# A change to a kernel

A Trainium2 kernel in raw Bass. Each change is traced through the code before it is run; then its result is given, and at the end why.

## The inputs

From the reference program:

~~~python
kernel_name = 'mk_lm_tower_d1_tok_ids1024_r4_e086c0'
~~~

The reference program's inputs, by name, type and shape:

~~~text
x: int32 [4, 2048]
L0_tok_emb_0: float32 [5000, 256]
L0_tok_proj_0: float32 [256, 256]
L0_tok_emb_1: float32 [5000, 64]
L0_tok_proj_1: float32 [256, 64]
L0_tok_emb_2: float32 [15000, 16]
L0_tok_proj_2: float32 [256, 16]
L0_tok_emb_3: float32 [7000, 4]
L0_tok_proj_3: float32 [256, 4]
L0_attn_Wq: float32 [256, 256]
L0_attn_Wk: float32 [256, 256]
L0_attn_Wv: float32 [256, 256]
L0_attn_Wo: float32 [256, 256]
L0_attn_fmq_w: float32 [32, 32]
L0_attn_fmq_b: float32 [32]
L0_attn_fmk_w: float32 [32, 32]
L0_attn_fmk_b: float32 [32]
L0_attn_rms_w: float32 [32]
L0_ffn_router_prob: float32 [4, 512, 4]
L0_ffn_norm_w: float32 [256]
L0_ffn_norm_b: float32 [256]
L0_ffn_q_w: float32 [256, 256]
L0_ffn_q_b: float32 [256]
L0_ffn_k_w: float32 [256, 256]
L0_ffn_k_b: float32 [256]
L0_ffn_v_w: float32 [256, 256]
L0_ffn_v_b: float32 [256]
L0_ffn_o_w: float32 [256, 256]
L0_ffn_o_b: float32 [256]
~~~

## The kernel

This version passes the check below. Parts that the changes do not touch are left out, as marked.

~~~python
import concourse.bass as bass
from concourse import mybir
from contextlib import ExitStack
import numpy as np
F32 = mybir.dt.float32
F32R = mybir.dt.float32r
I32 = mybir.dt.int32
ALU = mybir.AluOpType
ACT = mybir.ActivationFunctionType
AX = mybir.AxisListType
P = 128
B, T, D, H, E = 4, 2048, 256, 8, 4
DH = D // H
KD = D // P
NB = T // E
TB = NB // P
CUT = [0, 5000, 10000, 25000, 32000]
DE = [256, 64, 16, 4]
ECOL = [0, 256, 320, 336, 340]
TAIL = ECOL[4] - 256
EPS = 1e-5
QSCALE = float(2 * DH) ** -0.5
PAIRS = H // 2
NK = [2, 1, 1, 1]
MK = [[128, 128], [128], [64], [32]]
NKSUM = [0, 2, 3, 4, 5]
class Chain:
    def __init__(self, eng, sem, base=0):
        self.eng, self.sem, self.base, self.k = eng, sem, base, 0
    def link(self, ins):
        self.k += 1
        ins.then_inc(self.sem, 1)
        self.eng.wait_ge(self.sem, self.base + self.k)
def rsqrt(dve, chain, out, v, half):
    chain.link(dve.tensor_scalar(out.bitcast(I32), v.bitcast(I32), -0.5, float(0x5F3759DF),
# ... lines 36 to 40 left out
def split_product(pe, out, left, right, first, last):
    pe.matmul(out, left[0], right[0], start=first, stop=False)
    pe.matmul(out, left[0], right[1], start=False, stop=False)
    return pe.matmul(out, left[1], right[0], start=False, stop=last)
def token_stage(nc, a, scr):
    ctx = ExitStack()
    with ctx:
        def sb(name, shape, dt=F32):
            return ctx.enter_context(nc.sbuf_tensor(name, shape, dt))
        sems = {}
        def sem(name):
            if name not in sems:
                sems[name] = ctx.enter_context(nc.semaphore("s1_" + name))
            return sems[name]
        bank = [ctx.enter_context(nc.psum_tensor(f"tb{i}", [P, 512], F32)) for i in range(8)]
# ... lines 56 to 75 left out
        def index_block(dve, f, par):
            dve.tensor_copy(idx_blk[:, par, :, :], index[:, :, bass.ds(4 * f, 4)]).then_inc(sem("indexed"), 1)
        def gather(pool, par):
            for tile in range(TB):
                for i in range(4):
# ... lines 81 to 84 left out
        with ExitStack() as setup:
            def tmp(name, shape, dt=F32):
                return setup.enter_context(nc.sbuf_tensor(name, shape, dt))
# ... lines 88 to 102 left out
            LOADS = 20
            with nc.Block() as block:
# ... lines 105 to 114 left out
                def _(sp):
                    sp.dma_start(tokens[:, :], a["tokens"]).then_inc(sem("tokens_loaded"), 16)
                    loads = [(wq_rows[:, :, :], rows(a["Wq"])), (wk_rows[:, :, :], rows(a["Wk"])),
                             (wv_t[:, :, :], rows(a["Wv_t"])), (fq_t[:, :, :], rows(a["q_w_t"])),
                             (fk_t[:, :, :], rows(a["k_w_t"])), (fv_t[:, :, :], rows(a["v_w_t"])),
                             (wo_t[:, :, :], rows(a["Wo_t"])),
                             (proj_t[:, 0:2, :], rows(a["proj_0_t"])), (proj_t[0:64, 2, :], a["proj_1_t"]),
                             (proj_t[64:80, 2, :], a["proj_2_t"]), (proj_t[80:84, 2, :], a["proj_3_t"]),
                             (fv_b[:, :], a["v_b"].rearrange("(a n) -> a n", a=1).broadcast_to([P, D]))]
                    for dst, src in [(fq_b, "q_b"), (fk_b, "k_b"), (nw, "norm_w"), (nb, "norm_b")]:
                        loads += [(dst[:, k:k + 1], column(a[src][k * P:(k + 1) * P])) for k in range(KD)]
                    assert len(loads) == LOADS
                    for dst, src in loads:
                        sp.dma_start(dst, src).then_inc(sem("loaded"), 16)
                @block.gpsimd
                def _(pool):
                    pool.memset(ident[:, :], 0.0).then_inc(sem("const"), 1)
                    pool.memset(mask[:, :, :], 1.0).then_inc(sem("const"), 1)
                    pool.wait_ge(sem("const"), 2)
                    pool.affine_select(out=ident[:, :], in_=ident[:, :], compare_op=ALU.not_equal, fill=1.0,
                                       base=0, pattern=[[-1, P]], channel_multiplier=1).then_inc(sem("const"), 1)
                    pool.affine_select(out=mask[:, :, :], in_=mask[:, :, :], compare_op=ALU.is_ge, fill=0.0,
                                       base=0, pattern=[[0, 4], [1, P]], channel_multiplier=-1)\
                        .then_inc(sem("const"), 1)
                    pool.wait_ge(sem("indexed"), 1)
                    gather(pool, 0)
                @block.scalar
                def _(act):
                    act.wait_ge(sem("zeroed"), 2)
                    for j in range(4):
                        rows32 = slice(DH * j, DH * j + DH)
                        act.dma_start(fm_q[rows32, j, 0, :], a["fmq_w_t"]).then_inc(sem("fm_loaded"), 16)
                        act.dma_start(fm_k[rows32, j, 0, :], a["fmk_w_t"]).then_inc(sem("fm_loaded"), 16)
                    for j in range(4):
                        rows32 = slice(DH * j, DH * j + DH)
                        for dst, src in ((rms_col, "rms_w"), (bq_feat, "fmq_b"), (bk_feat, "fmk_b")):
                            act.dma_start(dst[rows32, :], column(a[src])).then_inc(sem("by_head_loaded"), 16)
                    act.wait_ge(sem("loaded"), LOADS * 16)
                    for n, (dst, src) in enumerate(loaded_splits):
                        if n == len(loaded_splits) - 1:
                            act.wait_ge(sem("wo_scaled"), 1)
                        act.copy(dst[0], src).then_inc(sem("rounded"), 1)
                    for k in range(KD):
                        act.wait_ge(sem("feat_w"), k + 1)
                        for dst, src in combined_splits[2 * k:2 * k + 2]:
                            act.copy(dst[0], src).then_inc(sem("rounded"), 1)
                @block.vector
                def _(dve):
                    c = Chain(dve, sem("setup_dve"))
                    dve.memset(fm_q[:, :, :, :], 0.0).then_inc(sem("zeroed"), 1)
                    dve.memset(fm_k[:, :, :, :], 0.0).then_inc(sem("zeroed"), 1)
                    dve.memset(state[:, :, :], 0.0).then_inc(sem("zeroed"), 1)
                    dve.wait_ge(sem("tokens_loaded"), 16)
                    for i in range(4):
                        dve.tensor_scalar(lower[:, i, :], tokens[:, :], float(CUT[i]), 0.0,
                                          ALU.subtract, ALU.max)
                        dve.tensor_scalar(above[:, i, :], tokens[:, :], float(CUT[i]), None, ALU.is_ge)
                        ins = dve.tensor_scalar(member[:, i, :], tokens[:, :], float(CUT[i + 1]), None,
                                                ALU.is_lt)
                    c.link(ins)
                    for i in range(4):
                        ins = dve.tensor_scalar(index[:, i, :], lower[:, i, :],
                                                float(CUT[i + 1] - CUT[i] - 1), None, ALU.min)
                    c.link(ins)
                    index_block(dve, 0, 0)
                    index_block(dve, 1, 1)
                    c.link(dve.tensor_tensor(member[:, :, :], member[:, :, :], above[:, :, :], ALU.mult))
                    dve.wait_ge(sem("fm_loaded"), 8 * 16)
                    for fm in (fm_q, fm_k):
                        dve.tensor_scalar(fm[:, :, 1, :], fm[:, :, 0, :], -1.0, None, ALU.mult)\
                            .then_inc(sem("negated"), 1)
                    dve.wait_ge(sem("by_head_loaded"), 12 * 16)
                    for b in (bq_feat, bk_feat):
                        for r in (DH, 3 * DH):
                            dve.tensor_scalar(b[r:r + DH, :], b[r:r + DH, :], -1.0, None, ALU.mult)
                    dve.wait_ge(sem("loaded"), LOADS * 16)
                    dve.tensor_scalar(wo_s[:, :, :], wo_t[:, :, :], rms_col[:, 0:1], QSCALE,
                                      ALU.mult, ALU.mult).then_inc(sem("wo_scaled"), 1)
                    dve.wait_ge(sem("wo_scaled"), 1)
                    for n, (dst, src) in enumerate(loaded_splits + combined_splits):
                        dve.wait_ge(sem("rounded"), n + 1)
                        dve.tensor_tensor(dst[1], src, dst[0].bitcast(F32), ALU.subtract)
                @block.tensor
                def _(pe):
                    pe.wait_ge(sem("negated"), 2)
                    pe.wait_ge(sem("loaded"), LOADS * 16)
                    for k in range(KD):
                        for j in range(KD):
                            pe.matmul(bank[2 * k][:, j * 256:j * 256 + 256], wq_rows[:, j, k * P:k * P + P],
                                      fm_q[:, :, :, :].rearrange("p a b c -> p (a b c)"), start=True, stop=True)
                            last = pe.matmul(bank[2 * k + 1][:, j * 256:j * 256 + 256],
                                             wk_rows[:, j, k * P:k * P + P],
                                             fm_k[:, :, :, :].rearrange("p a b c -> p (a b c)"),
                                             start=True, stop=True)
                        last.then_inc(sem("feat_w"), 1)
# ... lines 210 to 212 left out
        both = sb("both", [P, 3, TB])
# ... lines 214 to 239 left out
        hi = sb("hi", [P, 4, NB], F32R)
        lo = sb("lo", [P, 4, NB], F32R)
        v2 = sb("v2", [P, TB, D])
        BLOCKS = B * E
# ... lines 244 to 253 left out
        def place(t, u):
            return t + u // E, u % E
        def is_last(n):
            return isinstance(n, int) and n == BLOCKS - 1
        FRONT_LINKS, LINKS, OLD_LINKS, LAST_LINKS = 15, 50, 16, 35
        with nc.Block() as block:
            @block.gpsimd
            def _(pool):
                def residual(n):
                    pool.wait_ge(sem("x2_ready"), n + 1)
                    pool.tensor_tensor(resid[:, :, :], h1[:, :, :], x2[:, :, :], ALU.add)\
                        .then_inc(sem("resid_ready"), 1)
                def turn(n, t, u):
                    if not (isinstance(n, int) and n == 0):
                        residual(n - 1)
                    if not (isinstance(n, int) and n + 2 >= BLOCKS):
                        gather(pool, u % 2)
                gather(pool, 1)
                pool.wait_ge(sem("indexed"), 3)
                turns(turn)(pool)
                residual(BLOCKS - 1)
            @block.sync
            def _(sp):
                def turn(n, t, u):
                    b, e = place(t, u)
                    cols = slice(e * NB, e * NB + NB)
                    sp.wait_ge(sem("resid_ready"), n + 1)
                    sp.dma_start(scr["resid"][bass.ds(n, 1)].rearrange("a p t d -> (a p) t d"),
                                 resid[:, :, :]).then_inc(sem("resid_stored"), 16)
                    for j in range(4):
                        row = 4 * b + 2 * (j % 2) + j // 2
                        sp.wait_ge(sem("hi_ready"), 4 * n + j + 1)
                        sp.dma_start(scr["hi"][bass.ds(row, 1), :, cols].rearrange("a p c -> (a p) c"),
                                     hi[:, j, :].bitcast(F32)).then_inc(sem("hi_stored"), 16)
                        sp.wait_ge(sem("lo_ready"), 4 * n + j + 1)
                        sp.dma_start(scr["lo"][bass.ds(row, 1), :, cols].rearrange("a p c -> (a p) c"),
                                     lo[:, j, :].bitcast(F32)).then_inc(sem("lo_stored"), 16)
                    sp.wait_ge(sem("v2_ready"), n + 1)
                    for k in range(KD):
                        sp.dma_start(scr["v"][bass.ds(8 * b + 4 * k + e, 1)].rearrange("a p t d -> (a p) t d"),
                                     v2[:, :, k * P:k * P + P]).then_inc(sem("v2_stored"), 16)
                turns(turn)(sp)
                sp.wait_ge(sem("resid_stored"), 16 * 4 * B)
                sp.wait_ge(sem("hi_stored"), 64 * 4 * B)
                sp.wait_ge(sem("lo_stored"), 64 * 4 * B)
                sp.wait_ge(sem("v2_stored"), 32 * 4 * B)
            @block.tensor
            def _(pe):
# ... lines 302 to 322 left out
                def front_c(f):
# ... lines 324 to 327 left out
                    for k in range(KD):
# ... lines 329 to 331 left out
                        mm.then_inc(sem("x1_t_done"), 1)
                def front_d(f, part):
                    if part == "queries":
                        pe.wait_ge(sem("x1_t_ready"), f + 1)
# ... lines 336 to 453 left out
                def turn(n, t, u):
                    (b, e), (old_b, old_e) = place(t, u), place(t, u - 1)
                    old = not (isinstance(n, int) and n == 0)
                    new = not is_last(n)
                    chunk_scores(n, e, 0)
                    if new:
                        front_a(n + 1, (e + 1) % 2, False)
                    chunk_outputs(n, b, e, 0)
                    chunk_scores(n, e, 1)
                    chunk_tokens(n, 0)
                    if new:
                        front_b(n + 1)
                    chunk_outputs(n, b, e, 1)
                    chunk_scores(n, e, 2)
                    chunk_tokens(n, 1)
                    if old:
                        back_h(n - 1, old_e, new)
                    chunk_outputs(n, b, e, 2)
                    chunk_scores(n, e, 3)
                    chunk_tokens(n, 2)
                    if old:
                        back_i(n - 1, old_b, old_e, new)
                    if new:
                        front_c(n + 1)
                    chunk_outputs(n, b, e, 3)
                    if new:
                        front_d(n + 1, "queries")
                    chunk_tokens(n, 3)
                    if new:
                        front_d(n + 1, "keys")
                    back_f(n)
                    if new:
                        front_d(n + 1, "values")
                    back_g(n, b, e)
# ... lines 488 to 496 left out
            def _(act):
                def normalize(name, out, src, scale, shift):
                    for tile in range(TB):
                        ins = act.activation(out[:, tile, :], src[:, tile, :], ACT.Identity,
                                             scale=scale[:, tile:tile + 1], bias=shift[:, tile:tile + 1])
                    ins.then_inc(sem(name + "_ready"), 1)
                def make_x1(n, par):
                    act.wait_ge(sem("x1_stats"), n + 1)
                    normalize("x1", x1, h_sb[:, par], scale_1, shift_1)
                def make_x2(n):
                    act.wait_ge(sem("x2_stats"), n + 1)
                    normalize("x2", x2, h1, scale_2[:, 0], shift_2[:, 0])
                def make_xn(n):
                    normalize("xn", xn, h1, scale_2[:, 1], shift_2[:, 1])
                def front_a(f):
                    for k in range(3):
                        w = P if k < 2 else TAIL
                        act.wait_ge(sem("emb_t_done"), 3 * f + k + 1)
                        act.copy(emb_t[0][0:w, k, :], bank[k][0:w, :]).then_inc(sem("emb_t_rounded"), 1)
                def front_b(f, par):
                    for half in range(2):
                        act.wait_ge(sem("h_done"), 2 * f + half + 1)
                        act.mul(h_sb[:, par, 2 * half:2 * half + 2, :].rearrange("p a b -> p (a b)"),
                                bank[half][:, :], float(D) ** 0.5).then_inc(sem("h_ready"), 1)
                def front_c(f):
                    for k in range(KD):
                        act.wait_ge(sem("x1_t_done"), 2 * f + k + 1)
                        act.copy(x1_t[0][:, k, :], bank[k][:, :]).then_inc(sem("x1_t_rounded"), 1)
                def front_d(f, par, part):
                    for j in {"queries": range(PAIRS), "keys": range(PAIRS, 2 * PAIRS), "values": ()}[part]:
                        act.wait_ge(sem("y_done"), 8 * f + j + 1)
# ... lines 528 to 536 left out
                def keys(n, c):
                    act.wait_ge(sem("k_tok_done"), 4 * n + c + 1)
                    act.copy(k_tok[:, c % 2, :], bank[3][:, :]).then_inc(sem("k_tok_ready"), 1)
                def outputs(n, c):
                    act.wait_ge(sem("o_t_done"), 4 * n + c + 1)
                    act.copy(o_t[:, :], bank[6][:, 0:D]).then_inc(sem("o_t_ready"), 1)
                def by_token(n, c):
                    act.wait_ge(sem("o_done"), 4 * n + c + 1)
                    act.copy(o_sb[:, c, :], bank[6][:, D:2 * D]).then_inc(sem("o_ready"), 1)
                def back_f(n):
                    for k in range(KD):
                        act.wait_ge(sem("o_nt_done"), 2 * n + k + 1)
                        act.copy(o_nt[0][:, k, :], bank[4 + k][:, :]).then_inc(sem("o_nt_rounded"), 1)
# ... lines 550 to 565 left out
                def turn(n, t, u):
                    par = (u + 1) % 2
                    old = not (isinstance(n, int) and n == 0)
                    new = not is_last(n)
                    if new:
                        front_a(n + 1)
                    keys(n, 0)
                    outputs(n, 0)
                    keys(n, 1)
                    by_token(n, 0)
                    if new:
                        front_b(n + 1, par)
                    if old:
                        make_x2(n - 1)
                    outputs(n, 1)
                    keys(n, 2)
                    if old:
                        make_xn(n - 1)
                    by_token(n, 1)
                    if old:
                        back_h(n - 1, *place(t, u - 1))
                    outputs(n, 2)
                    keys(n, 3)
                    if new:
                        make_x1(n + 1, par)
                    by_token(n, 2)
                    if old:
                        back_i(n - 1)
                    if new:
                        front_c(n + 1)
                    outputs(n, 3)
                    if new:
                        front_d(n + 1, par, "queries")
                    by_token(n, 3)
                    if new:
                        front_d(n + 1, par, "keys")
                    back_f(n)
                    if new:
                        front_d(n + 1, par, "values")
# ... lines 605 to 614 left out
                back_i(BLOCKS - 1)
            @block.vector
            def _(dve):
                def moments(c, src):
# ... lines 619 to 659 left out
                def front_b(c, f, par):
                    dve.wait_ge(sem("h_ready"), 2 * f + 2)
                    layernorm(c, h_sb[:, par])
# ... lines 663 to 680 left out
                def squares(chain, n, c):
                    dve.wait_ge(sem("o_ready"), 4 * n + c + 1)
                    chain.link(dve.tensor_tensor(o_sq[:, :], o_sb[:, c, :], o_sb[:, c, :], ALU.mult))
                    chain.link(dve.tensor_reduce(ss[:, c * H:c * H + H],
                                                 o_sq[:, :].rearrange("p (h d) -> p h d", h=H), AX.X, ALU.add))
# ... lines 686 to 709 left out
                def back_g2(chain, n):
                    if not (isinstance(n, int) and n == 0):
                        dve.wait_ge(sem("resid_stored"), 16 * n)
                    two_layernorms(chain, h1)
                def back_h(b, e):
                    for k, m in enumerate(MK[e]):
                        dve.wait_ge(sem("xn_t_rounded"), 5 * b + NKSUM[e] + k + 1)
                        dve.tensor_tensor(xn_t[1][0:m, k, :], xn_f[0:m, k, :],
                                          xn_t[0][0:m, k, :].bitcast(F32), ALU.subtract)\
                            .then_inc(sem("xn_t_ready"), 1)
                def back_i(n):
# ... lines 721 to 723 left out
                    for j in range(4):
                        dve.wait_ge(sem("hi_ready"), 4 * n + j + 1)
                        b = fq_b if j < 2 else fk_b
                        dve.scalar_tensor_tensor(lo[:, j, :], bank[(j + 1) % 3][:, :],
                                                 b[:, j % 2:j % 2 + 1], hi[:, j, :].bitcast(F32),
                                                 ALU.add, ALU.subtract).then_inc(sem("lo_ready"), 1)
                    for half in range(2):
# ... lines 731 to 735 left out
                def turn(n, t, u):
                    (b, e), (old_b, old_e) = place(t, u), place(t, u - 1)
                    old = not (isinstance(n, int) and n == 0)
                    new = not is_last(n)
                    chain = Chain(dve, sem("dve_order"), FRONT_LINKS + (LINKS * n - OLD_LINKS if old else 0))
                    if old:
                        back_g(chain, n - 1, old_e % 2)
                    if e == 0:
                        dve.wait_ge(sem("attn_done"), 8 * n + 1)
                        dve.memset(state[:, :, :], 0.0).then_inc(sem("state_ready"), 1)
                        dve.wait_ge(sem("state_ready"), 17 * b + 1)
                    if not (isinstance(n, int) and n + 2 >= BLOCKS):
                        index_block(dve, n + 2, e % 2)
                    scores(n, e, 0)
                    if old:
                        back_g2(chain, n - 1)
                    if new:
                        front_a2(n + 1)
                    new_state(n, e, 0)
                    scores(n, e, 1)
                    squares(chain, n, 0)
                    new_state(n, e, 1)
                    scores(n, e, 2)
                    squares(chain, n, 1)
                    if new:
                        front_b(chain, n + 1, (e + 1) % 2)
                    if old:
                        back_h(old_b, old_e)
                    new_state(n, e, 2)
                    scores(n, e, 3)
                    squares(chain, n, 2)
                    if old:
                        back_i(n - 1)
                    if new:
                        front_c(n + 1)
                    new_state(n, e, 3)
                    if not (isinstance(n, int) and n + 2 >= BLOCKS):
                        front_a(n + 2, e % 2, 2 * t + u // 2 + 2)
                    squares(chain, n, 3)
                    rms(chain, n)
                    back_f(n)
                    assert not (old and new) or chain.k == LINKS, chain.k
                    assert old or chain.k == LINKS - OLD_LINKS, chain.k
                    assert new or chain.k == LAST_LINKS, chain.k
# ... lines 780 to 793 left out
def attention_stage(nc, a, scr, prefetch):
    KT = T // P
    QB = T // 512
    SCALE = float(D) ** -0.5
    RING = 8
    BY_PE = [9, 11, 12, 14, 15]
    BY_POOL = [k for k in range(KT) if k not in BY_PE]
    NADD = len(BY_POOL) - 1
    NMAX = KT * QB
    LEAD = 2
    SLOTS = 7
    TOTAL_AT, INVERT_AT, BACK_AT, OUT_AFTER = 3, 4, 6, 4
    ROWS = 3 * DH
    NEG = ROWS + 2
    second = [(b, 1, e) for b in range(B) for e in range(3)]
    tasks = []
    for b in range(B):
        tasks.append([(b, 0, e) for e in range(E)])
        tasks.append([(b, h, e) for h in (2, 3) for e in range(2)])
        tasks.append([(b, h, 0) for h in range(4, H)])
        if b:
            tasks.append(second[4 * b - 4:4 * b])
    assert sorted(x for task in tasks for x in task) == \
        sorted((b, h, e) for b in range(B) for e in range(E) for h in range(H >> e))
    TASKS = len(tasks)
    heads, load_of = [], []
    for g, task in enumerate(tasks):
        mine = sorted({(b, h) for b, h, e in task})
        load_of.append([len(heads) + mine.index((b, h)) for b, h, e in task])
        heads += [(g, b, h) for b, h in mine]
    slot_of = [[m % SLOTS for m in loads] for loads in load_of]
    round_of = [[m // SLOTS + 1 for m in loads] for loads in load_of]
    def max_units(g, kt):
        i = QB * (kt + LEAD)
        ahead = g + 1 + i // NMAX
        return [(ahead, i % NMAX + a) for a in range(QB)] if ahead < TASKS else []
    seq, seq_last = [], []
    for kt in range(KT):
        for j in range(QB):
            seq.append(("scores", kt, j))
# ... lines 834 to 837 left out
    NU = len(seq)
    assert NU == KT * QB + QB
    def last_in_bank(i):
        return max(p for p in range(NU) if p % 3 == i % 3)
    ctx = ExitStack()
    with ctx:
        def sb(name, shape, dt=F32):
            return ctx.enter_context(nc.sbuf_tensor(name, shape, dt))
        sems = {}
        def sem(name):
            if name not in sems:
                sems[name] = ctx.enter_context(nc.semaphore("s2_" + name))
            return sems[name]
        bank = [ctx.enter_context(nc.psum_tensor(f"ab{i}", [P, 512], F32)) for i in range(8)]
        max_bank, score_bank, out_bank, sum_bank = bank[0:3], bank[3:6], bank[6], bank[7]
        qs = [sb(f"qs{i}", [P, T], F32R) for i in range(3)]
        ks = [sb(f"ks{i}", [P, T], F32R) for i in range(SLOTS)]
        vs = [sb(f"vs{i}", [P, KT, DH]) for i in range(SLOTS)]
        probs = sb("probs", [P, RING, T])
        prob_sum = sb("prob_sum", [P, 2, T])
        ones = sb("ones", [P, DH])
        ident2 = sb("ident2", [P, P])
        part_max = sb("part_max", [P, 2, KT, QB])
        max_parts = sb("max_parts", [P, QB, 2])
        neg = sb("neg", [P, 2, 2, QB])
        neg_rows = sb("neg_rows", [8, QB, P], F32R)
        o_raw = sb("o_raw", [P, 512])
        sums_t = sb("sums_t", [P, 512])
        inv = sb("inv", [P, 512 // DH])
        inv_wide = sb("inv_wide", [P, 512 // DH, DH])
        inv_rows = sb("inv_rows", [P, 512])
        o_out = sb("o_out", [P, 512])
        with nc.Block() as block:
            @block.vector
            def _(dve):
                dve.memset(ones[:, :], 1.0)
                for k in ks:
                    dve.memset(k[ROWS:NEG, :].bitcast(F32), 1.0)
            @block.gpsimd
            def _(pool):
                pool.memset(ident2[:, :], 0.0).then_inc(sem("zero"), 1)
                pool.wait_ge(sem("zero"), 1)
                pool.affine_select(out=ident2[:, :], in_=ident2[:, :], compare_op=ALU.not_equal, fill=1.0,
                                   base=0, pattern=[[-1, P]], channel_multiplier=1)
        with nc.Block() as block:
            @block.sync
            def _(sp):
                def load_queries(g):
                    if g >= 3:
                        sp.wait_ge(sem("pv_done"), KT * (g - 2))
                    for j, (b, h, e) in enumerate(tasks[g]):
                        row, cols = 4 * b + 2 * (h // 4), slice(DH * (h % 4), DH * (h % 4) + DH)
                        for n, part in enumerate(("hi", "hi", "lo")):
                            sp.dma_start(qs[g % 3][DH * n:DH * n + DH, j * 512:j * 512 + 512].bitcast(F32),
                                         scr[part][row, cols, e * NB:e * NB + NB]).then_inc(sem(f"q_loaded{g % 3}"), 16)
                def load_head(m):
                    g, b, h = heads[m]
                    slot = m % SLOTS
                    if m >= SLOTS:
                        sp.wait_ge(sem("pv_done"), KT * (heads[m - SLOTS][0] + 1))
                    row, cols = 4 * b + 2 * (h // 4) + 1, slice(DH * (h % 4), DH * (h % 4) + DH)
                    for n, part in enumerate(("hi", "lo", "hi")):
                        sp.dma_start(ks[slot][DH * n:DH * n + DH, :].bitcast(F32), scr[part][row, cols, :])\
                            .then_inc(sem(f"k_loaded{slot}"), 16)
                    for e in range(E):
                        sp.dma_start(vs[slot][:, TB * e:TB * e + TB, :],
                                     scr["v"][8 * b + 4 * (h // 4) + e, :, :, cols]).then_inc(sem(f"v_loaded{slot}"), 16)
                def store(g):
                    sp.wait_ge(sem("out_ready"), g + 1)
                    for j, (b, h, e) in enumerate(tasks[g]):
                        sp.dma_start(scr["attn"][8 * b + 4 * (h // 4) + e, DH * (h % 4):DH * (h % 4) + DH, :],
                                     o_out[DH * j:DH * j + DH, :]).then_inc(sem("out_stored"), 16)
                def maxima(g, r):
                    sp.wait_ge(sem("unit_emptied"), r + 1 if g == 0 else
                               QB + NU * (g - 1) + seq.index(("maxima", r)) + 1)
                    sp.dma_start(qs[g % 3][ROWS:NEG, r * 512:r * 512 + 512].bitcast(F32),
                                 neg_rows[:, r, :].bitcast(F32))\
                        .then_inc(sem("rows_loaded" if r < QB - 1 else "last_rows_loaded"), 16)
                made = [0]
                def load_heads(goal, done):
                    while made[0] < len(heads) and heads[made[0]][0] <= goal and \
                            (made[0] < SLOTS or heads[made[0] - SLOTS][0] <= done):
                        load_head(made[0])
                        made[0] += 1
                def turn(g):
                    load_heads(g + 2, g - 1)
                    if g and g + 2 < TASKS:
                        load_queries(g + 2)
                    for r in range(QB):
                        if r == QB // 2 and g:
                            store(g - 1)
                        if g + 1 < TASKS:
                            maxima(g + 1, r)
                load_queries(0)
                load_heads(0, -1)
                load_queries(1)
                load_heads(1, -1)
                load_queries(2)
                load_heads(2, -1)
                for r in range(QB):
                    maxima(0, r)
                for g in range(TASKS):
                    turn(g)
                prefetch(sp)
                store(TASKS - 1)
                sp.wait_ge(sem("out_stored"), 16 * QB * TASKS)
            @block.tensor
            def _(pe):
                def max_unit(g, i):
                    if i == 0:
                        pe.wait_ge(sem(f"q_loaded{g % 3}"), 192 * (g // 3 + 1))
                    if i % KT == 0:
                        pe.wait_ge(sem(f"k_loaded{slot_of[g][i // KT]}"), 48 * round_of[g][i // KT])
                    if i >= 3:
                        pe.wait_ge(sem("max_reduced"), NMAX * g + i - 2)
                    elif g:
                        p = max(p for p in range(NMAX) if p % 3 == i)
                        pe.wait_ge(sem("max_reduced"), NMAX * (g - 1) + p + 1)
                    qt, j = i // QB, i % QB
                    pe.matmul(max_bank[i % 3][:, :], qs[g % 3][0:ROWS, qt * P:qt * P + P],
                              ks[slot_of[g][qt // QB]][0:ROWS, j * 512:j * 512 + 512], start=True, stop=True)\
                        .then_inc(sem("max_done"), 1)
                def maxima(g, r, out):
                    pe.wait_ge(sem("neg_ready"), QB * g + r + 1)
                    pe.transpose(out[0:8, 0:P], neg[:, r % 2].rearrange("p a q -> p (a q)"),
                                 ident2[:, :]).then_inc(sem("unit_done"), 1)
                def total(g):
                    pe.wait_ge(sem("pool_added"), NADD * (g + 1))
                    for j in range(QB):
                        mm = pe.matmul(sum_bank[DH * j:DH * j + DH, :], ones[:, :],
                                       prob_sum[:, g % 2, j * 512:j * 512 + 512], start=False, stop=True)
                    mm.then_inc(sem("sum_done"), 1)
                def sem_base(g):
                    return QB + NU * g
                def values(g, kt):
                    s = (seq_last if g == TASKS - 1 else seq).index(("scores", kt, QB - 1))
                    pe.wait_ge(sem("unit_emptied"), sem_base(g) + s + 1)
                    if kt == 0:
                        for slot, n in sorted(set(zip(slot_of[g], round_of[g]))):
                            pe.wait_ge(sem(f"v_loaded{slot}"), 64 * n)
                        if g:
                            pe.wait_ge(sem("o_copied"), g)
                    for j in range(QB):
                        mm = pe.matmul(out_bank[DH * j:DH * j + DH, :], vs[slot_of[g][j]][:, kt, :],
                                       probs[:, kt % RING, j * 512:j * 512 + 512],
                                       start=(kt == 0), stop=(kt == KT - 1))
                    mm.then_inc(sem("pv_done"), 1)
                def sums(g, kt):
                    if kt == BY_PE[0] and g:
                        pe.wait_ge(sem("sum_read"), g)
                    for j in range(QB):
                        mm = pe.matmul(sum_bank[DH * j:DH * j + DH, :], ones[:, :],
                                       probs[:, kt % RING, j * 512:j * 512 + 512],
                                       start=(kt == BY_PE[0]), stop=False)
                    mm.then_inc(sem("tile_summed"), 1)
                def turn(g):
                    order = seq_last if g == TASKS - 1 else seq
                    def through(unit):
                        i = order.index(unit)
                        if i >= 3:
                            pe.wait_ge(sem("unit_emptied"), sem_base(g) + i - 2)
                        elif g:
                            pe.wait_ge(sem("unit_emptied"), sem_base(g) - NU + last_in_bank(i) + 1)
                        return score_bank[i % 3]
                    for kt in range(KT):
                        made = max_units(g, kt)
                        for j in range(QB):
                            if kt == 0 and j == 0:
                                if g == 0:
                                    pe.wait_ge(sem("unit_emptied"), QB)
                                pe.wait_ge(sem("rows_loaded"), 48 * (g + 1))
                            if kt == 0 and j == QB - 1:
                                pe.wait_ge(sem("last_rows_loaded"), 16 * (g + 1))
                            out = through(("scores", kt, j))
                            pe.matmul(out[:, :], ks[slot_of[g][j]][0:NEG, kt * P:kt * P + P],
                                      qs[g % 3][0:NEG, j * 512:j * 512 + 512], start=True, stop=True)\
                                .then_inc(sem("unit_done"), 1)
                            i = order.index(("scores", kt, j)) + 1
                            if i < len(order) and order[i][0] == "maxima":
                                maxima(g + 1, order[i][1], through(order[i]))
                            if made:
                                max_unit(*made[j])
                        if kt >= 1:
                            values(g, kt - 1)
                            if kt - 1 in BY_PE:
                                sums(g, kt - 1)
                        elif g:
                            values(g - 1, KT - 1)
                            sums(g - 1, KT - 1)
                        if kt == TOTAL_AT and g:
                            total(g - 1)
                for i in range(NMAX + QB * LEAD):
                    max_unit(i // NMAX, i % NMAX)
                    if i % KT == QB - 1 and i > KT:
                        r = i // KT - 1
                        if r == QB - 1:
                            pe.wait_ge(sem("unit_emptied"), 1)
                        maxima(0, r, score_bank[(NU - QB + r) % 3])
                for g in range(TASKS):
                    turn(g)
                values(TASKS - 1, KT - 1)
                sums(TASKS - 1, KT - 1)
                total(TASKS - 1)
            @block.scalar
            def _(act):
                def maxima_rows(src, r, count):
                    act.wait_ge(sem("unit_done"), count)
                    act.copy(neg_rows[:, r, :], src[0:8, 0:P]).then_inc(sem("unit_emptied"), 1)
                def copy_out(g):
                    act.wait_ge(sem("pv_done"), KT * (g + 1))
                    act.copy(o_raw[:, :], out_bank[:, :]).then_inc(sem("o_copied"), 1)
                def spread(g):
                    act.wait_ge(sem("inv_ready"), g + 1)
                    act.copy(inv_wide[:, :, :], inv[:, :].unsqueeze(2).broadcast_to([P, 512 // DH, DH]))\
                        .then_inc(sem("inv_spread"), 1)
                def turn(g):
                    for i, unit in enumerate(seq_last if g == TASKS - 1 else seq):
                        if unit == ("scores", 1, 0) and g:
                            copy_out(g - 1)
                        if unit == ("scores", INVERT_AT + 1, 2) and g:
                            spread(g - 1)
                        count = QB + NU * g + i + 1
                        if unit[0] == "maxima":
                            maxima_rows(score_bank[i % 3], unit[1], count)
                            continue
                        kt, j = unit[1], unit[2]
                        old = (kt - RING) % KT
                        if j == 0 and old in BY_POOL:
                            adds = max(BY_POOL.index(old), 1)
                            if kt >= RING:
                                act.wait_ge(sem("pool_added"), NADD * g + adds)
                            elif g:
                                act.wait_ge(sem("pool_added"), NADD * (g - 1) + adds)
                        act.wait_ge(sem("unit_done"), count)
                        act.activation(probs[:, kt % RING, j * 512:j * 512 + 512], score_bank[i % 3][:, :],
                                       ACT.Exp, scale=SCALE).then_inc(sem("unit_emptied"), 1)
                    if g:
                        act.wait_ge(sem("out_ready"), g)
                for r in range(QB):
                    maxima_rows(score_bank[(NU - QB + r) % 3], r, r + 1)
                for g in range(TASKS):
                    turn(g)
                copy_out(TASKS - 1)
                spread(TASKS - 1)
            @block.gpsimd
            def _(pool):
                def normalise(g):
                    pool.wait_ge(sem("o_copied"), g + 1)
                    pool.wait_ge(sem("inv_back"), g + 1)
                    pool.tensor_tensor(o_out[:, :], o_raw[:, :], inv_rows[:, :], ALU.mult)\
                        .then_inc(sem("out_ready"), 1)
                def turn(g):
                    acc = prob_sum[:, g % 2, :]
                    for n in range(1, len(BY_POOL)):
                        kt = BY_POOL[n]
                        s = (seq_last if g == TASKS - 1 else seq).index(("scores", kt, QB - 1))
                        pool.wait_ge(sem("unit_emptied"), QB + NU * g + s + 1)
                        other = probs[:, BY_POOL[0] % RING, :] if n == 1 else acc
                        pool.tensor_tensor(acc, other, probs[:, kt % RING, :], ALU.add)\
                            .then_inc(sem("pool_added"), 1)
                        if n == OUT_AFTER and g:
                            normalise(g - 1)
                        pool.wait_ge(sem("pool_added"), NADD * g + n)
                    if g:
                        pool.wait_ge(sem("out_stored"), 16 * QB * g)
                for g in range(TASKS):
                    turn(g)
                normalise(TASKS - 1)
            @block.vector
            def _(dve):
                def reduce_unit(g, i):
                    qt, j = i // QB, i % QB
                    r = qt // QB
                    dve.wait_ge(sem("max_done"), NMAX * g + i + 1)
                    dve.tensor_reduce(part_max[:, r % 2, qt, j:j + 1], max_bank[i % 3][:, :], AX.X, ALU.max)\
                        .then_inc(sem("max_reduced"), 1)
                    if i % KT == KT - 1:
                        dve.wait_ge(sem("max_reduced"), NMAX * g + i + 1)
                        part = part_max[:, r % 2, QB * r:QB * r + QB, :]
                        whole, rounded = max_parts[:, :, 0], max_parts[:, :, 1].bitcast(F32R)
                        dve.tensor_reduce(neg[:, r % 2, 0, :].bitcast(F32R), part, AX.X, ALU.max, negate=True)
                        dve.tensor_reduce(whole, part, AX.X, ALU.max, negate=True).then_inc(sem("row_max"), 1)
                        dve.tensor_reduce(rounded, part, AX.X, ALU.max).then_inc(sem("row_max"), 1)
                        dve.wait_ge(sem("row_max"), 2 * (QB * g + r) + 2)
                        dve.tensor_reduce(neg[:, r % 2, 1, :], max_parts[:, :, :], AX.X, ALU.add)\
                            .then_inc(sem("neg_ready"), 1)
                def invert(g):
                    dve.wait_ge(sem("sum_done"), g + 1)
                    dve.transpose(sums_t[:, :], sum_bank[:, :]).then_inc(sem("sum_read"), 1)
                    dve.wait_ge(sem("sum_read"), g + 1)
                    dve.reciprocal(inv[:, :], sums_t[:, 0:512:DH]).then_inc(sem("inv_ready"), 1)
                def back(g):
                    dve.wait_ge(sem("inv_spread"), g + 1)
                    dve.transpose(inv_rows[:, :], inv_wide[:, :, :].rearrange("p a b -> p (a b)"))\
                        .then_inc(sem("inv_back"), 1)
                def turn(g):
                    for kt in range(KT):
                        for of, i in max_units(g, kt):
                            reduce_unit(of, i)
                        if kt == INVERT_AT and g:
                            invert(g - 1)
                        if kt == BACK_AT and g:
                            back(g - 1)
                    if g:
                        dve.wait_ge(sem("out_ready"), g)
                for i in range(NMAX + QB * LEAD):
                    reduce_unit(i // NMAX, i % NMAX)
                for g in range(TASKS):
                    turn(g)
                invert(TASKS - 1)
                back(TASKS - 1)
class OutputBuffers:
    def __init__(self, nc, ctx, a, scr):
        self.a, self.scr = a, scr
        self.w_t = ctx.enter_context(nc.sbuf_tensor("ow_t", [P, KD, D], F32))
        self.bias = ctx.enter_context(nc.sbuf_tensor("o_bias", [P, D], F32))
        self.res = [[ctx.enter_context(nc.sbuf_tensor(f"res0{e}", [P, TB, D], F32)) for e in range(E)]]
        self.weights = ctx.enter_context(nc.semaphore("s3_weights"))
        self.res_loaded = [[ctx.enter_context(nc.semaphore(f"s3_res_loaded{i}{e}")) for e in range(E)]
                           for i in range(2)]
    def load_residual(self, eng, b, i, e):
        eng.dma_start(self.res[i][e][:, :, :], self.scr["resid"][bass.ds(4 * b + e, 1)]
                      .rearrange("a p t d -> (a p) t d")).then_inc(self.res_loaded[i][e], 16)
    def prefetch(self, eng):
# ... lines 1162 to 1167 left out
def output_stage(nc, scr, out, early):
    ctx = ExitStack()
    with ctx:
        def sb(name, shape, dt=F32):
            return ctx.enter_context(nc.sbuf_tensor(name, shape, dt))
        sems = {}
        def sem(name):
            if name not in sems:
                sems[name] = ctx.enter_context(nc.semaphore("s3_" + name))
            return sems[name]
        bank = [ctx.enter_context(nc.psum_tensor(f"ob{i}", [P, 2, D], F32)) for i in range(8)]
        w_t, bias, res = early.w_t, early.bias, early.res
        res.append([sb(f"res1{e}", [P, TB, D]) for e in range(E)])
        attn = [[sb(f"attn{j}{e}", [P, NK[e], NB]) for e in range(E)] for j in range(2)]
        rows = out.rearrange("b (e t p) d -> (b e) p t d", e=E, p=P)
        with nc.Block() as block:
            @block.sync
            def _(sp):
                def load(b, j, e):
                    for k, m in enumerate(MK[e]):
                        sp.dma_start(attn[j][e][0:m, k, :], scr["attn"][bass.ds(8 * b + 4 * k + e, 1), 0:m, :]
                                     .rearrange("a d q -> (a d) q")).then_inc(sem(f"attn_loaded{j}{e}"), 16)
                for j in range(2):
                    for e in range(E):
                        load(j, j, e)
                        if j:
                            early.load_residual(sp, j, j, e)
                with sp.Fori(1, B // 2) as i:
                    for j in range(2):
                        for e in range(E):
                            sp.wait_ge(sem(f"stored{j}{e}"), 16 * i)
                            load(2 * i + j, j, e)
                            early.load_residual(sp, 2 * i + j, j, e)
            @block.scalar
            def _(act):
                with act.Fori(0, B // 2) as i:
                    for j in range(2):
                        for e in range(E):
                            n = 8 * i + 4 * j + e
                            act.wait_ge(sem("sum_ready"), n + 1)
                            act.dma_start(rows[bass.ds(n, 1)].rearrange("a p t d -> (a p) t d"),
                                          res[j][e][:, :, :]).then_inc(sem(f"stored{j}{e}"), 16)
                for j in range(2):
                    for e in range(E):
                        act.wait_ge(sem(f"stored{j}{e}"), 16 * B // 2)
            @block.tensor
            def _(pe):
                pe.wait_ge(early.weights, 32)
                def batch(i, j, first):
                    for e in range(E):
                        m = D >> e
                        pe.wait_ge(sem(f"attn_loaded{j}{e}"), 16 * NK[e] * (i + 1))
                        if not first:
                            pe.wait_ge(sem("sum_ready"), 8 * i + 4 * j + e - 3)
                        for tile in range(TB):
                            for k, mk in enumerate(MK[e]):
                                mm = pe.matmul(bank[2 * e + tile // 2][:, tile % 2, 0:m],
                                               attn[j][e][0:mk, k, tile * P:tile * P + P], w_t[0:mk, k, 0:m],
                                               start=(k == 0), stop=(k == NK[e] - 1))
                        mm.then_inc(sem("proj_done"), 1)
                batch(0, 0, True)
                batch(0, 1, False)
                with pe.Fori(1, B // 2) as i:
                    batch(i, 0, False)
                    batch(i, 1, False)
            @block.vector
            def _(dve):
                dve.wait_ge(early.weights, 32)
                with dve.Fori(0, B // 2) as i:
                    for j in range(2):
                        for e in range(E):
                            n, m = 8 * i + 4 * j + e, D >> e
                            dve.wait_ge(early.res_loaded[j][e], 16 * (i + 1))
                            dve.tensor_tensor(res[j][e][:, :, 0:m], res[j][e][:, :, 0:m],
                                              bias[:, 0:m].unsqueeze(1).broadcast_to([P, TB, m]), ALU.add)\
                                .then_inc(sem("biased"), 1)
                            dve.wait_ge(sem("biased"), n + 1)
                            dve.wait_ge(sem("proj_done"), n + 1)
                            for half in range(2):
                                x = res[j][e][:, 2 * half:2 * half + 2, 0:m]
                                ins = dve.tensor_tensor(x, bank[2 * e + half][:, :, 0:m], x, ALU.add)
                            ins.then_inc(sem("sum_ready"), 1)
def build(nc, a, out):
    def scratch(name, shape):
        return nc.dram_tensor(name, shape, F32, kind="Internal").ap()
    scr = {
        "hi": scratch("scr_hi", (B * 2 * 2, P, T)),
        "lo": scratch("scr_lo", (B * 2 * 2, P, T)),
        "v": scratch("scr_v", (B * 2 * E, P, TB, P)),
        "resid": scratch("scr_resid", (B * E, P, TB, D)),
        "attn": scratch("scr_attn", (B * 2 * E, P, NB)),
    }
    token_stage(nc, a, scr)
    with ExitStack() as ctx:
        early = OutputBuffers(nc, ctx, a, scr)
        attention_stage(nc, a, scr, early.prefetch)
        output_stage(nc, scr, out, early)
_ARRAYS = {
    "tokens": None,
# ... lines 1267 to 1276 left out
def kernel(**inputs):
    import concourse.bacc as _bacc
    from concourse.bass_utils import run_bass_kernel_spmd as _run
    nc = _bacc.Bacc("TRN2", target_bir_lowering=False, num_devices=1)
    arrays, aps = {}, {}
    for name, source in _ARRAYS.items():
# ... lines 1283 to 1290 left out
        aps[name] = nc.dram_tensor("in_" + name, x.shape, mybir.dt.from_np(x.dtype), kind="ExternalInput").ap()
    out = nc.dram_tensor("out_0", (B, T, D), F32, kind="ExternalOutput").ap()
# ... lines 1293 to 1296 left out
~~~

## The check

Each version is built for the chip and then run in the instruction-level simulator with its race detector on. The run must end, and the outputs must be finite and agree with the reference within bounds. A version can fail by a data race, a semaphore race, a deadlock, NaN or inf, wrong values, a read of memory that it has not written, or a refusal by the build. The simulator fills memory that was never written with NaN and refuses most reads of bytes that still belong to an earlier tile.

## Change 1, to the kernel above

~~~diff
--- before.py
+++ after.py
@@ -868,18 +868,6 @@
         inv_rows = sb("inv_rows", [P, 512])
         o_out = sb("o_out", [P, 512])
         with nc.Block() as block:
-            @block.vector
-            def _(dve):
-                dve.memset(ones[:, :], 1.0)
-                for k in ks:
-                    dve.memset(k[ROWS:NEG, :].bitcast(F32), 1.0)
-            @block.gpsimd
-            def _(pool):
-                pool.memset(ident2[:, :], 0.0).then_inc(sem("zero"), 1)
-                pool.wait_ge(sem("zero"), 1)
-                pool.affine_select(out=ident2[:, :], in_=ident2[:, :], compare_op=ALU.not_equal, fill=1.0,
-                                   base=0, pattern=[[-1, P]], channel_multiplier=1)
-        with nc.Block() as block:
             @block.sync
             def _(sp):
                 def load_queries(g):
@@ -928,7 +916,6 @@
                             store(g - 1)
                         if g + 1 < TASKS:
                             maxima(g + 1, r)
-                load_queries(0)
                 load_heads(0, -1)
                 load_queries(1)
                 load_heads(1, -1)
@@ -944,8 +931,10 @@
             @block.tensor
             def _(pe):
                 def max_unit(g, i):
-                    if i == 0:
-                        pe.wait_ge(sem(f"q_loaded{g % 3}"), 192 * (g // 3 + 1))
+                    if g == 0 and i % KT == 0:
+                        pe.wait_ge(sem(f"first_q_loaded{i // KT}"), 48)
+                    elif i == 0:
+                        pe.wait_ge(sem(f"q_loaded{g % 3}"), 192 * (g // 3 + (g % 3 > 0)))
                     if i % KT == 0:
                         pe.wait_ge(sem(f"k_loaded{slot_of[g][i // KT]}"), 48 * round_of[g][i // KT])
                     if i >= 3:
@@ -1026,6 +1015,7 @@
                             sums(g - 1, KT - 1)
                         if kt == TOTAL_AT and g:
                             total(g - 1)
+                pe.wait_ge(sem("ident_made"), 1)
                 for i in range(NMAX + QB * LEAD):
                     max_unit(i // NMAX, i % NMAX)
                     if i % KT == QB - 1 and i > KT:
@@ -1033,6 +1023,7 @@
                         if r == QB - 1:
                             pe.wait_ge(sem("unit_emptied"), 1)
                         maxima(0, r, score_bank[(NU - QB + r) % 3])
+                pe.wait_ge(sem("ones_made"), 1 + SLOTS)
                 for g in range(TASKS):
                     turn(g)
                 values(TASKS - 1, KT - 1)
@@ -1073,6 +1064,11 @@
                                        ACT.Exp, scale=SCALE).then_inc(sem("unit_emptied"), 1)
                     if g:
                         act.wait_ge(sem("out_ready"), g)
+                for j, (b, h, e) in enumerate(tasks[0]):
+                    row, cols = 4 * b + 2 * (h // 4), slice(DH * (h % 4), DH * (h % 4) + DH)
+                    for n, part in enumerate(("hi", "hi", "lo")):
+                        act.dma_start(qs[0][DH * n:DH * n + DH, j * 512:j * 512 + 512].bitcast(F32),
+                                      scr[part][row, cols, e * NB:e * NB + NB]).then_inc(sem(f"first_q_loaded{j}"), 16)
                 for r in range(QB):
                     maxima_rows(score_bank[(NU - QB + r) % 3], r, r + 1)
                 for g in range(TASKS):
@@ -1100,6 +1096,14 @@
                         pool.wait_ge(sem("pool_added"), NADD * g + n)
                     if g:
                         pool.wait_ge(sem("out_stored"), 16 * QB * g)
+                pool.memset(ident2[:, :], 0.0).then_inc(sem("zero"), 1)
+                pool.wait_ge(sem("zero"), 1)
+                pool.affine_select(out=ident2[:, :], in_=ident2[:, :], compare_op=ALU.not_equal, fill=1.0,
+                                   base=0, pattern=[[-1, P]], channel_multiplier=1).then_inc(sem("ident_made"), 1)
+                pool.wait_ge(sem("ident_made"), 1)
+                for i, rows in enumerate([ones[:, :]] + [k[ROWS:NEG, :].bitcast(F32) for k in ks]):
+                    pool.memset(rows, 1.0).then_inc(sem("ones_made"), 1)
+                    pool.wait_ge(sem("ones_made"), i + 1)
                 for g in range(TASKS):
                     turn(g)
                 normalise(TASKS - 1)
~~~

### Trace

1. The hunks, in order.
 - The first Block of `attention_stage` goes. DVE no longer fills `ones` and `ks[..][96:98]`, and Pool's build of `ident2` leaves that block, as does the block boundary itself.
 - SP's `load_queries(0)` goes.
 - PE's `max_unit` gets `first_q_loaded{i // KT}` ≥ 48 for task 0, and a new count on `q_loaded{g % 3}` for later tasks.
 - PE gets `wait_ge(sem("ident_made"), 1)` before the lead-in loop, and `wait_ge(sem("ones_made"), 1 + SLOTS)` before the turns.
 - ACT issues twelve DMAs into `qs[0]` rows 0..95 before `maxima_rows`.
 - Pool builds `ident2`, `ones` and the eight one-fills in the main block, before its turns.

2. Loading of task 0. `tasks[0]` is `[(0,0,0),(0,0,1),(0,0,2),(0,0,3)]`. ACT writes `qs[0][32n:32n+32, 512j:512j+512]` for n = 0..2 and j = 0..3, from "hi", "hi", "lo". These are the rows, columns and sources of the removed `load_queries(0)`. Each `first_q_loaded{j}` gets three DMAs of 16, so 48. The wait asks for the full total, so no partial completion of several DMAs can satisfy it.

3. Do the waits cover each column group before it is read? `KT`=16, `QB`=4, `NMAX`=64. `max_unit(0, i)` reads `qs[0][0:96, qt*128 ...]` with qt = i // 4.
 - i=0 waits on group 0 and reads columns 0..511 through i=15 (qt=3).
 - i=16 has qt=4, column 512, and waits on group 1.
 - i=32 waits on group 2.
 - i=48 has qt=12, column 1536, and waits on group 3; i=63 ends at column 2047.
 Every group is waited for at its first read. The later score matmuls of task 0 follow all four waits on the same PE stream.

4. Count for later tasks: `192 * (g // 3 + (g % 3 > 0))`.
 - g=1 and g=2 give 192, and one load of 12 DMAs gives 192.
 - g=3 gives 192. `q_loaded0` no longer receives task 0's load, so load 3 is its first.
 - g=4 gives 384, the second load on `q_loaded1`.
 - g=6 gives 384, the second on `q_loaded0`.
 - g=12 gives 768, from loads 3, 6, 9 and 12.
 - g=14, the last (12 tasks plus 3 from `second`, so `TASKS`=15), gives 960, from loads 2, 5, 8, 11 and 14.
 Every count agrees.

5. Could a later load raise the same semaphore before its wait passes? `load_queries(6)` waits for `pv_done` ≥ 64, meaning task 3's values are done. PE reaches those only after `max_unit(3, 0)` has passed at 192. No increment can mix in.

6. Overwrite of `qs[0]`. The second writer is SP's `load_queries(3)`, issued from turn 1 behind `pv_done` ≥ 16. The first writer is now another queue, so is write after write ordered? PE waited for all four `first_q_loaded` before its task 0 scores, and `values(0, 15)` raises `pv_done` to 16 after them. ACT's data landed before those PE waits passed, so the chain is ACT DMA, PE, SP. The reads of task 0 precede that increment on PE too, where matmuls complete in program order.

7. Rows 96..97 of `qs[0]`. SP's `maxima(0, r)` writes them behind `unit_emptied` ≥ r+1. ACT's loads touch rows 0..95 only, so these writers are disjoint. The first score matmul reads 98 rows: it waits for `unit_emptied` 4 and `rows_loaded` 48, and at j=3 for `last_rows_loaded` 16. Those waits are unchanged.

8. `ident2`. Pool does memset, `zero` ≥ 1, then `affine_select` with `ident_made` on completion. PE waits for 1 before its loop, and its first use is `maxima(0, 0)` at i=19 (19 % 16 = 3, 19 > 16). Later transposes come after it on PE. The in-place `affine_select` may read partitions of the memset only after the semaphore wait, which is present.

9. `ones` and the ks rows. The list has 1 + 7 = 8 entries, `SLOTS`=7, and PE waits for 8.
 - Before that wait PE runs only `max_unit` and `maxima`. `max_unit` reads `ks[..][0:ROWS]`, 96 rows, so rows 96..97 are untouched. `maxima` reads `neg` and `ident2`.
 - `sums`, `total` and the 98-row scores are all inside `turn` or after it, behind the wait.
 - Pool waits after each increment, so the increments are ordered and 8 can only mean all of them.

10. Do the new fills collide with SP's loads? `load_head` writes `ks[slot][0:96]` while Pool writes `ks[slot][96:98]`: different partitions. Later head loads also leave 96..97 alone, so the ones persist. Pool's operands are SBUF, start at partition 96, use 4-byte F32 and touch no PSUM. The bitcast matches the former DVE form, and a memset on Pool is an ordinary operation there.

11. Removed block boundary. The waits tied to it were only `zero`, kept within Pool, plus the implicit order of the three constant buffers, now carried by `ident_made` and `ones_made`. Does any other engine depend on it? DVE starts with `reduce_unit`, which waits on `max_done`. ACT's and SP's first DMAs read `scr["hi"]`, `scr["lo"]` and `scr["v"]`. SP of the token stage ends with waits on `hi_stored`, `lo_stored`, `v2_stored` and `resid_stored`, inside its own Block, whose end precedes this one.

12. Reused semaphores after `token_stage` leaves its ExitStack: could a clear meet the new early DMA increments? If a clear is emitted there, nothing printed shows it. `output_stage` is entered directly after `attention_stage` with one Block, whose SP immediately issues DMAs that increment fresh semaphores. The transition now has the same shape as that one, though the builder's treatment is not visible. This remains the least proven point.

13. Deadlock. ACT's twelve DMAs have no wait in front. SP's startup loads heads 0..6 (1 + 2 + 4 heads for tasks 0, 1 and 2), exactly `SLOTS`, with no blocking wait. Pool's setup waits only on itself, and then `turn(0)` waits on `unit_emptied`. PE's `ones_made` wait depends on Pool alone. No cycle exists.

14. Names and semaphores. The variables added in `_(act)` and `_(pool)` are locals that no nested helper reads free. Six semaphore names are added to roughly forty live ones, below the 256 on the core, of which some are reserved. No buffer grows.

15. Weighing. No fault was found in the counts, coverage or overwrite order. The riskiest new access is the 98-row score matmul reading Pool's ones in `ks`, closed by `pe.wait_ge(sem("ones_made"), 1 + SLOTS)`. The next is the cross-queue overwrite of `qs[0]`, closed by the `first_q_loaded` waits and `pv_done` ≥ 16. The remaining doubt is the lost boundary after the token stage. The forecast is that the version passes.

Verdict before the run: it passes the check (chance of passing: 88 in 100).

### Result

The version passed the check. It also gave the right result on a Trainium2 chip.

## Why change 1 passed

A near version failed with a data race:

~~~text
RaceCondition: Serialization hazard (Pool instruction with Q7 core 6 writing SBUF partitions 96-111 then Pool instruction with Q7 core 0 writing SBUF partitions 96-111): the earlier instruction is Pool instruction #285 and engine Pool is only synchronized with Pool instructions through #283 when the current instruction issues; two Q7 cores both reading, or both writing, the same 16 SBUF partitions at the same time can corrupt data and hang the Pool engine (seen on trn2 hardware). Make the Pool engine wait for the earlier instruction's completion before it issues the current one.
Earlier instruction:
[cut]
~~~

From that version to this one:

~~~diff
--- before.py
+++ after.py
@@ -1101,7 +1101,8 @@
                 pool.affine_select(out=ident2[:, :], in_=ident2[:, :], compare_op=ALU.not_equal, fill=1.0,
                                    base=0, pattern=[[-1, P]], channel_multiplier=1).then_inc(sem("ident_made"), 1)
-                pool.memset(ones[:, :], 1.0).then_inc(sem("ones_made"), 1)
-                for k in ks:
-                    pool.memset(k[ROWS:NEG, :].bitcast(F32), 1.0).then_inc(sem("ones_made"), 1)
+                pool.wait_ge(sem("ident_made"), 1)
+                for i, rows in enumerate([ones[:, :]] + [k[ROWS:NEG, :].bitcast(F32) for k in ks]):
+                    pool.memset(rows, 1.0).then_inc(sem("ones_made"), 1)
+                    pool.wait_ge(sem("ones_made"), i + 1)
                 for g in range(TASKS):
                     turn(g)
~~~

The place that could break most easily is Pool's run of fills. In a Pool compute instruction the Q7 cores are counted from the operand's start partition, which is a settled fact that the message bears out. The fill of `ones` starts at partition 0, so core 6 writes partitions 96-111. A fill of `k[ROWS:NEG, :]` starts at 96, so core 0 writes inside that same group of 16. By the Trainium skill's GPSIMD page, consecutive Pool instructions are no barrier between cores.

The near version issued all these fills with no wait between them. Its message names core 6 and then core 0 on 96-111, with Pool synchronised only through #283 while the earlier instruction is #285. The pair is likely the `ones` fill and the first `ks` fill. The message gives the rule: Pool must wait for the earlier instruction's completion.

This version has `pool.wait_ge(sem("ident_made"), 1)` before the fills and `pool.wait_ge(sem("ones_made"), i + 1)` after each one. The `ones` fill is therefore complete before the first `ks` fill. The wait at 8 also completes the last `ks` fill before the first full-height `tensor_tensor` in `turn(0)`, where the core map moves back. The buffers differ, so the hazard is about cores and partitions, not bytes.

The trace in hindsight. The forecast was right, but no step tested the deciding hazard. Step 9 quoted the right fact, "Pool waits after each increment", and used it only for the count of 8. Step 8 asked for a wait only for a read after a write. Step 10 noted the start at partition 96 and did not ask which core serves it. Step 15 therefore named other accesses as the riskiest.

Step 1 is false in "`ones` and the eight one-fills": the eight fills already include `ones`, and only seven are `ks` fills. Step 11 is false in "the three constant buffers": `ones`, `ident2` and seven `ks` buffers make nine. The query counts recompute as written: 192 for g=3, 768 for g=12, 960 for g=14.

The pass settles the doubt in steps 12 and 15 about the removed boundary for this build. Step 12 rested on builder behaviour that is not printed.

To carry over. When fills or other compute instructions move to Pool, compare the start partitions of neighbouring instructions: if a change of start puts two Q7 cores on the same 16 partitions, both reading or both writing, Pool needs a wait or an explicit drain for the earlier one's completion, even when the buffers differ.
